# Finer-grained first loads and splits for the opening two encode units, with the start-up semaphores and the bias load re-gated to match

A Trainium2 kernel in raw Bass, reviewed for correctness before it was run.

## The reference

~~~python
import numpy as np
import jax
import jax.numpy as jnp
def _softmax(x, axis=-1):
    return jax.nn.softmax(x, axis=axis)
def _gelu(x):
    return jax.nn.gelu(x, approximate=True)
def _silu(x):
    return jax.nn.silu(x)
def _sigmoid(x):
    return jax.nn.sigmoid(x)
def _layernorm(x, axis=-1, eps=1e-05):
    m = jnp.mean(x, axis=axis, keepdims=True)
    v = jnp.var(x, axis=axis, keepdims=True)
    return (x - m) / jnp.sqrt(v + eps)
def _scatter_add(tgt, idx, src, axis=0):
    return tgt.at[idx].add(src)
def _segment_sum(src, seg, n):
    return jax.ops.segment_sum(src, seg, n)
kernel_name = 'mk_rec_standalone_d1_rec_r8_5fa24f'
def setup_inputs(seed: int=0):
    np.random.seed(seed)
    _w = jnp.asarray
    def _rec_inputs():
        import jax
        import jax.numpy as jnp
        _rk = jax.random.key(seed)
        r_x = -0.000520686 + 1.00062 * jax.random.normal(jax.random.fold_in(_rk, 1), (2048, 2, 1024), jnp.float32)
        return r_x
    r_x = _rec_inputs()
    def _L0_rec_setup():
        import jax, jax.numpy as jnp
        import numpy as np
        B, L, D, F = (1024, 2, 1024, 4096)
        key = jax.random.key(seed)
        k1, k2, k3 = jax.random.split(key, 3)
        scale = 1.0 / np.sqrt(D)
        x = jax.random.normal(k1, (B, L, D), dtype=jnp.float32)
        W_enc = jax.random.normal(k2, (L, D, F), dtype=jnp.float32) * scale
        b_enc = jnp.zeros((F,), dtype=jnp.float32)
        W_dec = jax.random.normal(k3, (L, F, D), dtype=jnp.float32) * scale
        b_dec = jnp.zeros((L, D), dtype=jnp.float32)
        return {'x': x, 'W_enc': W_enc, 'b_enc': b_enc, 'W_dec': W_dec, 'b_dec': b_dec}
    _L0_rec_all = _L0_rec_setup()
    _L0_rec_in = {k: v for k, v in _L0_rec_all.items() if k in ('W_enc', 'b_enc', 'W_dec', 'b_dec')}
    del _L0_rec_all
    return {'r_x': r_x, 'L0_rec_W_enc': _L0_rec_in['W_enc'], 'L0_rec_b_enc': _L0_rec_in['b_enc'], 'L0_rec_W_dec': _L0_rec_in['W_dec'], 'L0_rec_b_dec': _L0_rec_in['b_dec']}
def reference(r_x, L0_rec_W_enc, L0_rec_b_enc, L0_rec_W_dec, L0_rec_b_dec):
    import jax
    import jax.numpy as jnp
    def _L0_rec_ref(x, W_enc, b_enc, W_dec, b_dec):
        import jax, jax.numpy as jnp
        import numpy as np
        B, L, D, F = (1024, 2, 1024, 4096)
        f = jax.nn.relu(jnp.einsum('bld,ldf->bf', x, W_enc) + b_enc)
        x_hat = jnp.einsum('bf,lfd->bld', f, W_dec) + b_dec
        return x_hat
    y = _L0_rec_ref(r_x, L0_rec_W_enc, L0_rec_b_enc, L0_rec_W_dec, L0_rec_b_dec)
    return y
_drawn_inputs = setup_inputs
def setup_inputs(seed=0):
    import zlib
    import numpy as np
    out = dict(_drawn_inputs(seed))
    spreads = {'L0_rec_b_enc': (0.0, 0.1), 'L0_rec_b_dec': (0.0, 0.1)}
    factors = {}
    for name, (base, spread) in spreads.items():
        noise = np.random.default_rng([zlib.crc32(name.encode()), seed]).standard_normal(out[name].shape)
        drawn = base * np.exp(spread * noise) if base else spread * noise
        out[name] = jnp.asarray(drawn.astype(out[name].dtype))
    for name, factor in factors.items():
        out[name] = (out[name] * factor).astype(out[name].dtype)
    return out
~~~

## The kernel before

This version passed the check below.

~~~python
from contextlib import ExitStack
import concourse.bass as bass
from concourse import mybir
P = 128
ROWS, LAYERS, WIDTH, F = 2048, 2, 1024, 4096
D = LAYERS * WIDTH
N = 512
BLOCKS = ROWS // N
ROW_TILES = N // P
K_TILES = D // P
GROUP = 8
GROUPS = F // P // GROUP
CHUNKS = D // N
UNIT = K_TILES * P
DEC_TILES = UNIT // N
X_TILES = UNIT // N
X_UNITS = K_TILES // X_TILES
PER_CHUNK = GROUP // DEC_TILES
ENC_UNITS = GROUP
DEC_UNITS = CHUNKS * PER_CHUNK
G_UNITS = ENC_UNITS + DEC_UNITS
B_UNITS = GROUPS * G_UNITS
RAW = 2
SLOTS = 2
LATENT_BANKS = 2
OUT_BANKS = ROW_TILES
QUARTERS = 4
def build(nc, xT, w_enc, b_enc, w_dec, b_dec, out):
    f32, f32r = mybir.dt.float32, mybir.dt.float32r
    ALU, ACT = mybir.AluOpType, mybir.ActivationFunctionType
    with ExitStack() as ctx:
        def sb(name, shape, dt=f32):
            return ctx.enter_context(nc.sbuf_tensor(name, shape, dt))
        def sem(name):
            return ctx.enter_context(nc.semaphore(name))
        x_hi = sb("x_hi", [P, K_TILES, N], f32r)
        x_lo = sb("x_lo", [P, K_TILES, N], f32r)
        f_hi = sb("f_hi", [P, GROUP, N], f32r)
        f_lo = sb("f_lo", [P, GROUP, N], f32r)
        w_hi = sb("w_hi", [P, SLOTS, UNIT], f32r)
        w_lo = sb("w_lo", [P, SLOTS, UNIT], f32r)
        w_raw = sb("w_raw", [P, RAW, UNIT])
        x_raw = sb("x_raw", [P, UNIT])
        latent = sb("latent", [P, LATENT_BANKS, N])
        out_sum = sb("out_sum", [P, ROW_TILES, D])
        b_dec_rows = sb("b_dec_rows", [P, D])
        b_enc_cols = sb("b_enc_cols", [P, F // P])
        latent_ps = [ctx.enter_context(nc.psum_tensor(f"latent_ps{i}", [P, N], f32))
                     for i in range(LATENT_BANKS)]
        out_ps = [ctx.enter_context(nc.psum_tensor(f"out_ps{i}", [P, N], f32)) for i in range(OUT_BANKS)]
        x_first_loaded = [sem(f"x_first_loaded{i}") for i in range(2 * X_UNITS)]
        w_first_loaded = [sem(f"w_first_loaded{i}") for i in range(QUARTERS)]
        w_loaded = [sem(f"w_loaded{i}") for i in range(RAW)]
        x_loaded = sem("x_loaded")
        b_enc_loaded = sem("b_enc_loaded")
        b_dec_loaded = sem("b_dec_loaded")
        out_stored = sem("out_stored")
        last_stored = sem("last_stored")
        first_hi_made = sem("first_hi_made")
        first_split = sem("first_split")
        w_hi_made = sem("w_hi_made")
        w_split = sem("w_split")
        x_hi_made = sem("x_hi_made")
        x_split = sem("x_split")
        quarters = sem("quarters")
        latent_made = sem("latent_made")
        latent_split = sem("latent_split")
        out_added = sem("out_added")
        out_free = sem("out_free")
        def unit(b, g, i):
            return b * B_UNITS + g * G_UNITS + i
        def raw_free(u):
            return u - RAW + 1
        def quarter_used(u, q):
            return u * QUARTERS + q + 1
        def unit_used(u):
            return quarter_used(u, QUARTERS - 1)
        def tiles_added(b, g, c):
            return ((b * GROUPS + g) * CHUNKS + c) * ROW_TILES + OUT_BANKS
        def x_part(buf, c):
            return buf[:, c * X_TILES:(c + 1) * X_TILES, :].rearrange("p k n -> p (k n)")
        HALF, QUARTER = UNIT // 2, UNIT // QUARTERS
        def first_pieces():
            for q in range(QUARTERS):
                w = slice(q * QUARTER, (q + 1) * QUARTER)
                for h in range(2):
                    x = slice(h * HALF, (h + 1) * HALF)
                    yield (x_part(x_hi, q)[:, x], x_part(x_lo, q)[:, x], out_sum[:, q, x],
                           xT[0, q, :, x], x_first_loaded[2 * q + h], h == 1)
                    if h == 0:
                        yield (w_hi[:, :, w], w_lo[:, :, w], w_raw[:, :, w],
                               w_enc[0:SLOTS, :, w].rearrange("t p n -> p t n"), w_first_loaded[q], False)
        block = ctx.enter_context(nc.Block())
        @block.sync
        def _(sp):
            def load_pair(b, g, i, w, n):
                for s in range(RAW):
                    sp.wait_ge(w_split, raw_free(unit(b, g, i + s)))
                    sp.dma_start(w_raw[:, s, :], w[g * GROUP + n * RAW + s, :, :],
                                 max_dma_last_dim=UNIT * 4).then_inc(w_loaded[s], 16)
            def load_group(b, g, after_first):
                with sp.Fori(after_first, ENC_UNITS // RAW) as n:
                    load_pair(b, g, n * RAW, w_enc, n)
                with sp.Fori(0, DEC_UNITS // RAW) as n:
                    load_pair(b, g, n * RAW + ENC_UNITS, w_dec, n)
            for _, _, raw, source, arrival, _ in first_pieces():
                sp.dma_start(raw, source).then_inc(arrival, 16)
            load_group(0, 0, 1)
            with sp.Fori(1, GROUPS) as g:
                load_group(0, g, 0)
            with sp.Fori(1, BLOCKS) as b:
                with sp.Fori(0, GROUPS) as g:
                    load_group(b, g, 0)
            for c in range(CHUNKS):
                for r in range(ROW_TILES):
                    sp.wait_ge(out_added, tiles_added(BLOCKS - 1, GROUPS - 1, c) + r + 1)
                    rows = slice((BLOCKS - 1) * N + r * P, (BLOCKS - 1) * N + (r + 1) * P)
                    cols = slice(c * N, (c + 1) * N)
                    sp.dma_start(out[rows, cols], out_sum[:, r, cols]).then_inc(last_stored, 16)
            sp.wait_ge(last_stored, 16 * CHUNKS * ROW_TILES)
        @block.gpsimd
        def _(pool):
            pool.sem_inc(out_free, 1)
            pool.wait_ge(first_split, QUARTERS)
            pool.dma_start(b_dec_rows[:, :], b_dec.partition_broadcast(P)).then_inc(b_dec_loaded, 16)
            with pool.Fori(0, BLOCKS - 1) as b:
                rows = out[bass.ds(b * N, N), :].rearrange("(r p) d -> p r d", p=P)
                for c in range(CHUNKS):
                    cols = slice(c * N, (c + 1) * N)
                    pool.wait_ge(out_added, tiles_added(b, GROUPS - 1, c + 1))
                    pool.dma_start(rows[:, :, cols], out_sum[:, :, cols]).then_inc(out_stored, 16)
                pool.wait_ge(out_stored, b * (16 * CHUNKS) + 16 * CHUNKS)
                pool.sem_inc(out_free, 1)
        @block.scalar
        def _(act):
            def make_w_hi(b, g, i):
                s, r = i % SLOTS, i % RAW
                act.wait_ge(w_loaded[r], (unit(b, g, i) - r) * (16 // RAW))
                act.wait_ge(quarters, unit_used(unit(b, g, i) - SLOTS))
                act.activation(w_hi[:, s, :], w_raw[:, r, :], ACT.Copy).then_inc(w_hi_made, 1)
            def make_latent(b, g, i):
                s = i % LATENT_BANKS
                act.wait_ge(quarters, unit_used(unit(b, g, i)))
                act.wait_ge(latent_split, (b * GROUPS + g) * GROUP + i + 1)
                bias = b_enc_cols[:, bass.ds(g * GROUP + i, 1)]
                act.activation(latent[:, s, :], latent_ps[s][:, :], ACT.Relu, bias=bias)
                act.activation(f_hi[:, i, :], latent_ps[s][:, :], ACT.Relu, bias=bias)\
                    .then_inc(latent_made, 1)
            def load_x(b, c):
                if c > 0:
                    act.wait_ge(x_split, (b - 1) * X_UNITS + c)
                act.dma_start(x_raw[:, :], xT[b, c, :, :], max_dma_last_dim=UNIT * 4).then_inc(x_loaded, 16)
            def make_x_hi(b, c):
                act.wait_ge(x_loaded, (b - 1) * (16 * X_UNITS) + 16 * (c + 1))
                act.activation(x_part(x_hi, c), x_raw[:, :], ACT.Copy).then_inc(x_hi_made, 1)
            def group(b, g, prepare_x=False, ends=False):
                for i in range(G_UNITS):
                    if not (ends and i + SLOTS >= G_UNITS):
                        make_w_hi(b, g, i + SLOTS)
                    if i < ENC_UNITS:
                        make_latent(b, g, i)
                    if prepare_x:
                        c, odd = divmod(i - ENC_UNITS, PER_CHUNK)
                        if i == 0:
                            load_x(b + 1, 0)
                        elif c >= 0 and not odd:
                            make_x_hi(b + 1, c)
                        elif 0 <= c < X_UNITS - 1:
                            load_x(b + 1, c + 1)
            act.dma_start(b_enc_cols[:, :], b_enc[:, :]).then_inc(b_enc_loaded, 16)
            for hi, _, raw, _, arrival, _ in first_pieces():
                act.wait_ge(arrival, 16)
                act.activation(hi, raw, ACT.Copy).then_inc(first_hi_made, 1)
            act.wait_ge(b_enc_loaded, 16)
            with act.Fori(0, BLOCKS - 1) as b:
                with act.Fori(0, GROUPS - 1) as g:
                    group(b, g)
                group(b, GROUPS - 1, prepare_x=True)
            with act.Fori(0, GROUPS - 1) as g:
                group(BLOCKS - 1, g)
            group(BLOCKS - 1, GROUPS - 1, ends=True)
        @block.vector
        def _(dve):
            def subtract(lo, raw, hi):
                return dve.tensor_tensor(lo, raw, hi.bitcast(f32), ALU.subtract)
            def make_w_lo(b, g, i):
                s, r = i % SLOTS, i % RAW
                dve.wait_ge(w_hi_made, unit(b, g, i) - SLOTS + 1)
                subtract(w_lo[:, s, :], w_raw[:, r, :], w_hi[:, s, :]).then_inc(w_split, 1)
            def split_latent(b, g, i):
                dve.wait_ge(latent_made, (b * GROUPS + g) * GROUP + i + 1)
                subtract(f_lo[:, i, :], latent[:, i % LATENT_BANKS, :], f_hi[:, i, :]).then_inc(latent_split, 1)
            def split_x(b, c):
                dve.wait_ge(x_hi_made, (b - 1) * X_UNITS + c + 1)
                subtract(x_part(x_lo, c), x_raw[:, :], x_part(x_hi, c)).then_inc(x_split, 1)
            def add_chunk(b, g, c, first):
                u = unit(b, g, ENC_UNITS + (c + 1) * PER_CHUNK - 1)
                cols = slice(c * N, (c + 1) * N)
                if first and c == 0:
                    dve.wait_ge(out_free, b + 1)
                for r in range(ROW_TILES):
                    dve.wait_ge(quarters, quarter_used(u, r))
                    onto = b_dec_rows[:, cols] if first else out_sum[:, r, cols]
                    dve.tensor_tensor(out_sum[:, r, cols], out_ps[r][:, :], onto, ALU.add)\
                        .then_inc(out_added, 1)
            def group(b, g, first=False, prepare_x=False, ends=False):
                for i in range(G_UNITS):
                    c, odd = divmod(i - ENC_UNITS, PER_CHUNK)
                    if c >= 0 and odd:
                        add_chunk(b, g, c, first)
                    if not (ends and i + SLOTS >= G_UNITS):
                        make_w_lo(b, g, i + SLOTS)
                    if i < ENC_UNITS:
                        split_latent(b, g, i)
                    elif prepare_x and not odd:
                        split_x(b + 1, c)
            dve.sem_inc(latent_split, LATENT_BANKS)
            dve.sem_inc(out_added, OUT_BANKS)
            for n, (hi, lo, raw, _, _, ends_quarter) in enumerate(first_pieces()):
                dve.wait_ge(first_hi_made, n + 1)
                split = subtract(lo, raw, hi)
                if ends_quarter:
                    split.then_inc(first_split, 1)
                elif n == 3 * QUARTERS - 2:
                    split.then_inc(w_split, SLOTS)
            dve.wait_ge(b_dec_loaded, 16)
            with dve.Fori(0, BLOCKS - 1) as b:
                group(b, 0, first=True)
                with dve.Fori(1, GROUPS - 1) as g:
                    group(b, g)
                group(b, GROUPS - 1, prepare_x=True)
            group(BLOCKS - 1, 0, first=True)
            with dve.Fori(1, GROUPS - 1) as g:
                group(BLOCKS - 1, g)
            group(BLOCKS - 1, GROUPS - 1, ends=True)
        @block.tensor
        def _(pe):
            def products(ps, a_hi, a_lo, b_hi, b_lo, start, stop):
                pe.matmul(ps, a_hi, b_hi, start=start, stop=False)
                pe.matmul(ps, a_hi, b_lo, start=False, stop=False)
                return pe.matmul(ps, a_lo, b_hi, start=False, stop=stop)
            def encode_quarter(j, q):
                for k in range(q * X_TILES, (q + 1) * X_TILES):
                    w = slice(k * P, (k + 1) * P)
                    last = products(latent_ps[j][:, :], w_hi[:, j, w], w_lo[:, j, w],
                                    x_hi[:, k, :], x_lo[:, k, :], k == 0, k == K_TILES - 1)
                return last
            def encode(b, g, i, j, first_block):
                pe.wait_ge(w_split, unit(b, g, i) + 1)
                if j == 0 and not first_block:
                    pe.wait_ge(x_split, b * X_UNITS)
                pe.wait_ge(latent_made, (b * GROUPS + g) * GROUP + i - LATENT_BANKS + 1)
                for q in range(QUARTERS):
                    last = encode_quarter(j, q)
                last.then_inc(quarters, QUARTERS)
            def decode(b, g, c, h):
                pe.wait_ge(w_split, unit(b, g, ENC_UNITS + c * PER_CHUNK + h) + 1)
                for r in range(ROW_TILES):
                    if h == 0:
                        pe.wait_ge(out_added, tiles_added(b, g, c) - OUT_BANKS + r + 1)
                    for t in range(DEC_TILES):
                        ft = h * DEC_TILES + t
                        if r == 0:
                            pe.wait_ge(latent_split, (b * GROUPS + g) * GROUP + ft + 1 + LATENT_BANKS)
                        w, rows = slice(t * N, (t + 1) * N), slice(r * P, (r + 1) * P)
                        last = products(out_ps[r][:, :], f_hi[:, ft, rows], f_lo[:, ft, rows],
                                        w_hi[:, h, w], w_lo[:, h, w], ft == 0, ft == GROUP - 1)
                    last.then_inc(quarters, 1)
            def group(b, g, after_first=0, first_block=False):
                with pe.Fori(after_first, ENC_UNITS // SLOTS) as n:
                    for j in range(SLOTS):
                        encode(b, g, n * SLOTS + j, j, first_block)
                with pe.Fori(0, CHUNKS) as c:
                    for h in range(PER_CHUNK):
                        decode(b, g, c, h)
            for q, j in ((0, 0), (0, 1), (1, 0), (1, 1), (2, 0), (3, 0), (2, 1), (3, 1)):
                pe.wait_ge(first_split, q + 1)
                last = encode_quarter(j, q)
                if q == QUARTERS - 1:
                    last.then_inc(quarters, QUARTERS)
            group(0, 0, after_first=1, first_block=True)
            with pe.Fori(1, GROUPS) as g:
                group(0, g, first_block=True)
            with pe.Fori(1, BLOCKS) as b:
                with pe.Fori(0, GROUPS) as g:
                    group(b, g)
def kernel(r_x, L0_rec_W_enc, L0_rec_b_enc, L0_rec_W_dec, L0_rec_b_dec):
    import numpy as np
    import concourse.bacc as bacc
    from concourse.bass_utils import run_bass_kernel_spmd
    def packed(a):
        return np.ascontiguousarray(a)
    x = np.asarray(r_x).reshape(BLOCKS, N, X_UNITS, X_TILES, P)
    we = np.asarray(L0_rec_W_enc).reshape(K_TILES, P, F // P, P)
    wd = np.asarray(L0_rec_W_dec).transpose(1, 0, 2).reshape(GROUPS, PER_CHUNK, DEC_TILES, P, CHUNKS, N)
    arrays = {
        "xT": packed(x.transpose(0, 2, 4, 3, 1)).reshape(BLOCKS, X_UNITS, P, UNIT),
        "w_enc": packed(we.transpose(2, 1, 0, 3)).reshape(GROUPS * ENC_UNITS, P, UNIT),
        "b_enc": packed(np.asarray(L0_rec_b_enc).reshape(F // P, P).T),
        "w_dec": packed(wd.transpose(0, 4, 1, 3, 2, 5)).reshape(GROUPS * DEC_UNITS, P, UNIT),
        "b_dec": packed(np.asarray(L0_rec_b_dec).reshape(D)),
    }
    nc = bacc.Bacc("TRN2", target_bir_lowering=False, num_devices=1)
    args = [nc.dram_tensor(name, a.shape, mybir.dt.from_np(a.dtype), kind="ExternalInput").ap()
            for name, a in arrays.items()]
    args.append(nc.dram_tensor("x_hat", [ROWS, D], mybir.dt.float32, kind="ExternalOutput").ap())
    build(nc, *args)
    got = run_bass_kernel_spmd(nc, [arrays], core_ids=[0])
    return got.results[0]["x_hat"].reshape(ROWS, LAYERS, WIDTH)
~~~

## The change

The opening of the kernel is cut into ten pieces (four of one k-tile, then six of two) instead of four quarters, so that the TensorEngine can start after the first 128-column weight slice and its single x tile have arrived and been split. Each piece is one weight load followed by one x load, and `first_split` now counts pieces. The first two latent tiles alternate piece by piece and then finish one after the other, so that the ScalarEngine can evacuate the first while the second is still running. The broadcast load of the decoder bias is held back behind later weight traffic so that it does not compete with the opening loads.

~~~diff
--- before.py
+++ after.py
@@ -23,8 +23,9 @@
 RAW = 2
 SLOTS = 2
 LATENT_BANKS = 2
 OUT_BANKS = ROW_TILES
+FIRST = [(k, k + 1) for k in range(X_TILES)] + [(k, k + 2) for k in range(X_TILES, K_TILES, 2)]
 QUARTERS = 4
 def build(nc, xT, w_enc, b_enc, w_dec, b_dec, out):
     f32, f32r = mybir.dt.float32, mybir.dt.float32r
     ALU, ACT = mybir.AluOpType, mybir.ActivationFunctionType
@@ -47,10 +48,10 @@
         b_enc_cols = sb("b_enc_cols", [P, F // P])
         latent_ps = [ctx.enter_context(nc.psum_tensor(f"latent_ps{i}", [P, N], f32))
                      for i in range(LATENT_BANKS)]
         out_ps = [ctx.enter_context(nc.psum_tensor(f"out_ps{i}", [P, N], f32)) for i in range(OUT_BANKS)]
-        x_first_loaded = [sem(f"x_first_loaded{i}") for i in range(2 * X_UNITS)]
-        w_first_loaded = [sem(f"w_first_loaded{i}") for i in range(QUARTERS)]
+        w_first_loaded = [sem(f"w_first_loaded{i}") for i in range(len(FIRST))]
+        x_first_loaded = [sem(f"x_first_loaded{i}") for i in range(len(FIRST))]
         w_loaded = [sem(f"w_loaded{i}") for i in range(RAW)]
         x_loaded = sem("x_loaded")
         b_enc_loaded = sem("b_enc_loaded")
         b_dec_loaded = sem("b_dec_loaded")
@@ -78,19 +79,16 @@
         def tiles_added(b, g, c):
             return ((b * GROUPS + g) * CHUNKS + c) * ROW_TILES + OUT_BANKS
         def x_part(buf, c):
             return buf[:, c * X_TILES:(c + 1) * X_TILES, :].rearrange("p k n -> p (k n)")
-        HALF, QUARTER = UNIT // 2, UNIT // QUARTERS
         def first_pieces():
-            for q in range(QUARTERS):
-                w = slice(q * QUARTER, (q + 1) * QUARTER)
-                for h in range(2):
-                    x = slice(h * HALF, (h + 1) * HALF)
-                    yield (x_part(x_hi, q)[:, x], x_part(x_lo, q)[:, x], out_sum[:, q, x],
-                           xT[0, q, :, x], x_first_loaded[2 * q + h], h == 1)
-                    if h == 0:
-                        yield (w_hi[:, :, w], w_lo[:, :, w], w_raw[:, :, w],
-                               w_enc[0:SLOTS, :, w].rearrange("t p n -> p t n"), w_first_loaded[q], False)
+            for n, (k, end) in enumerate(FIRST):
+                w = slice(k * P, end * P)
+                yield (w_hi[:, :, w], w_lo[:, :, w], w_raw[:, :, w],
+                       w_enc[0:SLOTS, :, w].rearrange("t p n -> p t n"), w_first_loaded[n])
+                c, x = k // X_TILES, slice(k % X_TILES * N, (k % X_TILES + end - k) * N)
+                yield (x_part(x_hi, c)[:, x], x_part(x_lo, c)[:, x], out_sum[:, c, x],
+                       xT[0, c, :, x], x_first_loaded[n])
         block = ctx.enter_context(nc.Block())
         @block.sync
         def _(sp):
             def load_pair(b, g, i, w, n):
@@ -102,9 +100,9 @@
                 with sp.Fori(after_first, ENC_UNITS // RAW) as n:
                     load_pair(b, g, n * RAW, w_enc, n)
                 with sp.Fori(0, DEC_UNITS // RAW) as n:
                     load_pair(b, g, n * RAW + ENC_UNITS, w_dec, n)
-            for _, _, raw, source, arrival, _ in first_pieces():
+            for _, _, raw, source, arrival in first_pieces():
                 sp.dma_start(raw, source).then_inc(arrival, 16)
             load_group(0, 0, 1)
             with sp.Fori(1, GROUPS) as g:
                 load_group(0, g, 0)
@@ -120,9 +118,9 @@
             sp.wait_ge(last_stored, 16 * CHUNKS * ROW_TILES)
         @block.gpsimd
         def _(pool):
             pool.sem_inc(out_free, 1)
-            pool.wait_ge(first_split, QUARTERS)
+            pool.wait_ge(w_split, 2 * SLOTS)
             pool.dma_start(b_dec_rows[:, :], b_dec.partition_broadcast(P)).then_inc(b_dec_loaded, 16)
             with pool.Fori(0, BLOCKS - 1) as b:
                 rows = out[bass.ds(b * N, N), :].rearrange("(r p) d -> p r d", p=P)
                 for c in range(CHUNKS):
@@ -167,9 +165,9 @@
                             make_x_hi(b + 1, c)
                         elif 0 <= c < X_UNITS - 1:
                             load_x(b + 1, c + 1)
             act.dma_start(b_enc_cols[:, :], b_enc[:, :]).then_inc(b_enc_loaded, 16)
-            for hi, _, raw, _, arrival, _ in first_pieces():
+            for hi, _, raw, _, arrival in first_pieces():
                 act.wait_ge(arrival, 16)
                 act.activation(hi, raw, ACT.Copy).then_inc(first_hi_made, 1)
             act.wait_ge(b_enc_loaded, 16)
             with act.Fori(0, BLOCKS - 1) as b:
@@ -215,14 +213,14 @@
                     elif prepare_x and not odd:
                         split_x(b + 1, c)
             dve.sem_inc(latent_split, LATENT_BANKS)
             dve.sem_inc(out_added, OUT_BANKS)
-            for n, (hi, lo, raw, _, _, ends_quarter) in enumerate(first_pieces()):
+            for n, (hi, lo, raw, _, _) in enumerate(first_pieces()):
                 dve.wait_ge(first_hi_made, n + 1)
                 split = subtract(lo, raw, hi)
-                if ends_quarter:
+                if n % 2 == 1:
                     split.then_inc(first_split, 1)
-                elif n == 3 * QUARTERS - 2:
+                elif n == 2 * len(FIRST) - 2:
                     split.then_inc(w_split, SLOTS)
             dve.wait_ge(b_dec_loaded, 16)
             with dve.Fori(0, BLOCKS - 1) as b:
                 group(b, 0, first=True)
@@ -238,10 +236,10 @@
             def products(ps, a_hi, a_lo, b_hi, b_lo, start, stop):
                 pe.matmul(ps, a_hi, b_hi, start=start, stop=False)
                 pe.matmul(ps, a_hi, b_lo, start=False, stop=False)
                 return pe.matmul(ps, a_lo, b_hi, start=False, stop=stop)
-            def encode_quarter(j, q):
-                for k in range(q * X_TILES, (q + 1) * X_TILES):
+            def encode_part(j, k_tiles):
+                for k in k_tiles:
                     w = slice(k * P, (k + 1) * P)
                     last = products(latent_ps[j][:, :], w_hi[:, j, w], w_lo[:, j, w],
                                     x_hi[:, k, :], x_lo[:, k, :], k == 0, k == K_TILES - 1)
                 return last
@@ -249,11 +247,9 @@
                 pe.wait_ge(w_split, unit(b, g, i) + 1)
                 if j == 0 and not first_block:
                     pe.wait_ge(x_split, b * X_UNITS)
                 pe.wait_ge(latent_made, (b * GROUPS + g) * GROUP + i - LATENT_BANKS + 1)
-                for q in range(QUARTERS):
-                    last = encode_quarter(j, q)
-                last.then_inc(quarters, QUARTERS)
+                encode_part(j, range(K_TILES)).then_inc(quarters, QUARTERS)
             def decode(b, g, c, h):
                 pe.wait_ge(w_split, unit(b, g, ENC_UNITS + c * PER_CHUNK + h) + 1)
                 for r in range(ROW_TILES):
                     if h == 0:
@@ -272,12 +268,15 @@
                         encode(b, g, n * SLOTS + j, j, first_block)
                 with pe.Fori(0, CHUNKS) as c:
                     for h in range(PER_CHUNK):
                         decode(b, g, c, h)
-            for q, j in ((0, 0), (0, 1), (1, 0), (1, 1), (2, 0), (3, 0), (2, 1), (3, 1)):
-                pe.wait_ge(first_split, q + 1)
-                last = encode_quarter(j, q)
-                if q == QUARTERS - 1:
+            apart = len(FIRST) - 4
+            order = [(n, j) for n in range(apart) for j in range(SLOTS)]
+            order += [(n, j) for j in range(SLOTS) for n in range(apart, len(FIRST))]
+            for n, j in order:
+                pe.wait_ge(first_split, n + 1)
+                last = encode_part(j, range(*FIRST[n]))
+                if n == len(FIRST) - 1:
                     last.then_inc(quarters, QUARTERS)
             group(0, 0, after_first=1, first_block=True)
             with pe.Fori(1, GROUPS) as g:
                 group(0, g, first_block=True)
~~~

## The check

The check is the build for the chip, then a run in the instruction-level simulator with its race detector on. The run must end, and the outputs must be finite and agree with the reference within bounds. The ways it can end:

A. it passes
B. a data race: two accesses to the same memory (SBUF, PSUM or DRAM) that nothing orders, a PSUM bank conflict among them
C. a semaphore race: a wait that different increments can meet, or an increment or clear that is not ordered with a wait and can change what the wait sees
D. deadlock or hang: instructions wait on each other for ever, whether the build finds the cycle, the simulator stops, or the run times out
E. NaN or inf turns up in an output or on the way
F. wrong values: finite, but they differ from the reference by more than the check allows
G. a read of memory that was never written or still holds another tile's data, or an access out of bounds
H. the build refuses the kernel: no space, an operand or instruction that the hardware rules do not allow, or a check of the builder such as low-precision accumulation
I. the chip stops the program with an error

## The review, before the run

**Highest risk: the new gate on the bias load.** GpSimd now runs `pool.wait_ge(w_split, 2 * SLOTS)`, a wait for 4, before the DMA that raises `b_dec_loaded`. `w_split` has two sources, both on the VectorEngine.
- The start-up loop runs `split.then_inc(w_split, SLOTS)` once, at n = 2*10-2 = 18. That gives 2.
- `make_w_lo` adds 1 per unit. It is called only inside `group(...)`.

Between them in the Vector stream stands the unchanged `dve.wait_ge(b_dec_loaded, 16)`. Vector therefore needs the bias before it can raise `w_split` to 3. GpSimd needs `w_split` at 4 before it will issue the bias load. No other engine increments either semaphore.

The old gate was `first_split >= QUARTERS`, which Vector met entirely before its bias wait, so no cycle existed.

**How the other engines stop.**
- SP loads units 2 and 3 (waits for 1 and 2 pass), then waits for `w_split >= 3` for unit 4.
- ACT makes `w_hi` for units 2 and 3 and latents 0 and 1 (`latent_split` starts at 2). It then waits for `w_loaded[0] >= 32`, which unit 4 would give.
- PE finishes both opening tiles (`quarters` = 8), then waits in `encode` for `w_split >= 3`.
- All five streams stand still with `w_split` at 2 and `b_dec_loaded` at 0.

**Start-up pieces.**
- `FIRST` has 10 entries covering k = 0..15 once. No two-tile entry crosses an x unit, since they start at 4, 6, 8, 10, 12 and 14.
- The x slice is `k % X_TILES * N` up to `(k % X_TILES + end - k) * N`. For (6, 8) that is 1024:2048 of unit 1, correct.
- The 20 pieces alternate w, x. n = 18 is the last weight piece and is even, so the `elif` is reached.
- Odd n gives ten `first_split` increments. PE's largest wait is 10.
- ACT raises `first_hi_made` 20 times, and Vector's wait for n + 1 ends at 20.
- Each load has its own semaphore, `w_first_loaded[n]` or `x_first_loaded[n]`, waited at 16. There are 38 semaphores in all.

**Ordering of buffers in the opening.**
- `w_raw` and `out_sum` (x staging) are written by SP's DMA, read by ACT after `arrival`, and read by Vector after `first_hi_made`. The reload of `w_raw` waits for `w_split`, raised on the last weight split, so it is safe.
- PE reads `w_hi`, `w_lo`, `x_hi` and `x_lo` after `first_split >= n + 1`. That follows the x split of piece n and the weight split before it in the same Vector queue.
- ACT's rewrite of `w_hi` slot 0 waits for `quarters >= 4`, and of slot 1 for 8.

**PSUM.** Tiles j = 0 and 1 use separate banks. `start` is set only at k = 0 and `stop` at k = 15, and each j walks n upwards, so accumulation is right. Both increment `quarters` by 4 at n = 9, with j = 0 first.

**Steady state.** `encode_part(j, range(K_TILES))` issues the same 48 matmuls as the four quarters did and increments by 4. `decode`, the x reload and the stores are untouched.

**Numerics and layout.** The three-product split and the host packing are unchanged. The uneven pieces keep the k order.

The place that deserves the least trust is `pool.wait_ge(w_split, 2 * SLOTS)` read against `dve.wait_ge(b_dec_loaded, 16)`.

Chances: A 2%, B 1%, C 1%, D 94%, E 0.5%, F 0.5%, G 0.5%, H 0.5%, I 0%.
Forecast: D.

## The result

The version deadlocked.

~~~text
DeadlockException: Deadlock detected!
simulate(): machine quiescent with 5 timeline(s) still parked — deadlock:
  core 0 I-1396: parked on SemWait { wait: SyncWait { sync_type: semaphore, id: 124, ant_name: Some("b_dec_loaded"), wait_mode: sem_ge_imm, wait_value: Some(16), wait_reg: None }, receive_overhead_ns: 11 }
  core 0 I-2415: parked on SemWait { wait: SyncWait { sync_type: semaphore, id: 130, ant_name: Some("w_split"), wait_mode: sem_ge_reg, wait_value: None, wait_reg: Some("PE_tmp_2411") }, receive_overhead_ns: 12 }
  core 0 I-3299: parked on SemWait { wait: SyncWait { sync_type: semaphore, id: 130, ant_name: Some("w_split"), wait_mode: sem_ge_reg, wait_value: None, wait_reg: Some("SP_tmp_79") }, receive_overhead_ns: 0 }
  core 0 I-3336: parked on SemWait { wait: SyncWait { sync_type: semaphore, id: 120, ant_name: Some("w_loaded0"), wait_mode: sem_ge_reg, wait_value: None, wait_reg: Some("Activation_tmp_532") }, receive_overhead_ns: 4 }
  core 0 I-350: parked on SemWait { wait: SyncWait { sync_type: semaphore, id: 130, ant_name: Some("w_split"), wait_mode: sem_ge_imm, wait_value: Some(4), wait_reg: None }, receive_overhead_ns: 8 }
  Core 0: PL waits for DVE, DVE waits for PL.
  The program has branches, so an instruction said to be still to come may never run.
  Core 0: PL is stuck at I-350 (DMACopy, kernel.py:123): w_split (Sem130) is 2 and must be >= 4. DVE I-1405 (TensorTensor, kernel.py:183) would add 1, but comes 3 instructions after I-1396, where DVE is stuck; 93 more instructions would add to it.
  Core 0: DVE is stuck at I-1396 (RegisterMove, just before kernel.py:183): b_dec_loaded (Sem124) is 0 and must be >= 16. PL I-350 (DMACopy, kernel.py:123) would add 16, but PL is stuck at it.
  Core 0: PE is stuck at I-2415 (RegisterAlu, just before kernel.py:237): w_split (Sem130) is 2 and must be >= 3. DVE I-1405 (TensorTensor, kernel.py:183) would add 1, but comes 3 instructions after I-1396, where DVE is stuck; 93 more instructions would add to it.
  Core 0: ACT is stuck at I-3336 (FusedRegOps, just before kernel.py:138): w_loaded0 (Sem120) is 16 and must be >= 32. SP I-86 (DMACopy, kernel.py:97) adds 16 on each pass of its loop, and SP is stuck in that loop at I-3299; 5 more instructions would add to it.
  Core 0: SP is stuck at I-3299 (FusedRegOps, just before kernel.py:97): w_split (Sem130) is 2 and must be >= 3. DVE I-1405 (TensorTensor, kernel.py:183) would add 1, but comes 3 instructions after I-1396, where DVE is stuck; 93 more instructions would add to it.
~~~

## The repair

A later version passed the same check. Against the failing version:

~~~diff
--- before.py
+++ after.py
@@ -195,6 +195,7 @@
                 u = unit(b, g, ENC_UNITS + (c + 1) * PER_CHUNK - 1)
                 cols = slice(c * N, (c + 1) * N)
                 if first and c == 0:
+                    dve.wait_ge(b_dec_loaded, 16)
                     dve.wait_ge(out_free, b + 1)
                 for r in range(ROW_TILES):
                     dve.wait_ge(quarters, quarter_used(u, r))
@@ -221,7 +222,6 @@
                     split.then_inc(first_split, 1)
                 elif n == 2 * len(FIRST) - 2:
                     split.then_inc(w_split, SLOTS)
-            dve.wait_ge(b_dec_loaded, 16)
             with dve.Fori(0, BLOCKS - 1) as b:
                 group(b, 0, first=True)
                 with dve.Fori(1, GROUPS - 1) as g:
~~~

## Which parts matter

Each of these was run through the same check:

- only the part of the repair at lines 198 to 198 (from `dve.wait_ge(out_free, b + 1)`) of the failing version: deadlocked, as before
- only the part of the repair at lines 224 to 224 (from `dve.wait_ge(b_dec_loaded, 16)`) of the failing version: failed with a data race ("RaceCondition: Single-core race (core 0) / READ(b_dec_rows) without proper synchronization with prior op WRITE(b_dec_rows) that updates b_dec_loaded to 16, but this READ only waited on b_dec_loaded >= 0. The prior op is SDMA packets on SWDGE queue 0 (qPoolDynamic) engines 0,1,2,3,4,5,6,7,8,9,10,11,12,13,14,15 (#0 on engine 0). / Prior Instruction I-350 :  PL DMACopy wait:S[w_split]>=4 out=[dt.float32@b_dec_rows_set:[[2048, 128], [1, 2048]]] in=[dt.float32@b_dec_set:[[0, 128], [1, 2048]]] queue=qPoolDynamic mode=Copy oob_is_err=True cce_op=AluOpType.bypas")

## Why

**The two lines.** GpSimd's stream holds, in this order, `pool.wait_ge(w_split, 2 * SLOTS)` and then the DMA into `b_dec_rows` with `.then_inc(b_dec_loaded, 16)`. Vector's stream holds, in this order, the opening split loop, `dve.wait_ge(b_dec_loaded, 16)`, and then `group(b, 0, first=True)`, whose `make_w_lo` calls raise `w_split`.

The change rewrote the first line. The second was already there and was not touched.

**The arithmetic.** In the opening loop `w_split` rises once, by `SLOTS` = 2, at n = 2 * 10 - 2 = 18. GpSimd waits for 4. The two missing increments come from `make_w_lo` for units 2 and 3, and both stand after Vector's bias wait.

Vector waits for GpSimd's DMA, and GpSimd waits for Vector's later increments. The tool prints this: `w_split (Sem130) is 2 and must be >= 4`, `b_dec_loaded (Sem124) is 0 and must be >= 16`, and "PL waits for DVE, DVE waits for PL".

The old gate, `first_split >= QUARTERS`, was met entirely by increments that Vector makes before its bias wait, so there was no cycle.

**The other three engines are victims.**
- PE waits for `w_split >= 3` in `encode` of unit 2.
- SP waits for `w_split >= 3` before it reloads a `w_raw` slot for unit 4, since `raw_free(4)` = 3.
- ACT waits for `w_loaded0 >= 32`, the load of unit 4, which SP has not issued.

**The repair.** It moves Vector's bias wait to `add_chunk`, under `if first and c == 0`, directly ahead of the first use of `b_dec_rows`. In `group` that call comes at i = 9, since `divmod(9 - 8, 2)` gives c = 0 with odd = 1. The trips i = 0 and i = 1 have by then run `make_w_lo` for units 2 and 3, so `w_split` has reached 4 and GpSimd can issue the load.

**Both halves are needed.**
- Adding the later wait while keeping the early one still deadlocked, because the early wait still stands ahead of `make_w_lo`.
- Deleting the early wait alone ended in a race on `b_dec_rows`. The cycle was gone, but so was the only order between GpSimd's write and Vector's read; the tool says that the read "only waited on b_dec_loaded >= 0".

The move is a cure and does not merely silence the check. The read is still ordered after the full increment of 16, and the reads for later chunks follow the wait in Vector's own stream. In later blocks the wait is already satisfied, as nothing clears `b_dec_loaded`.

**Lines with no part in it.** `FIRST`, the new piece order, `encode_part` and the per-piece semaphores stay unchanged in the passing version. The gate on `w_split`, which is half of the cycle, stays unchanged too. Putting the gate back on something the opening loop alone completes, such as `first_split >= len(FIRST)`, should also break the cycle (not run). The runs say nothing about whether delaying the bias load makes the kernel faster.

## On a chip

Yes: the five streams wait for semaphore counts that only each other's later instructions would complete, so a chip would hang as well, which rests on the code's order of waits and increments. The Trainium skill's page "Debugging Trainium Hangs" names an unsatisfiable set of semaphore waits as a cause of kernel hangs; no run on a chip is shown.

## The review in hindsight

The review was right in the letter and in the cause. The deciding step was to list every source of `w_split` with its place in Vector's stream: 2 from the opening loop, and the rest from `make_w_lo` "called only inside `group(...)`". It then noticed that the unchanged `dve.wait_ge(b_dec_loaded, 16)` lies between them.

That line appears in the diff only as context, so reading just the changed lines would not have been enough. The review also compared the old gate and said why that one had no cycle.

Its predicted stopping points match the tool's values: `w_split` at 2, `b_dec_loaded` at 0, SP and PE waiting for 3, and ACT waiting for 32 on `w_loaded[0]`. Its finding that the new start-up pieces are sound is borne out by the repaired version, which keeps them and passes.

## What to carry to other kernels

When a wait is moved to a different semaphore or a higher count, list each increment that it needs and where that increment stands in its own engine's stream. Then look for any wait ahead of those increments that depends on the engine being gated, unchanged lines included. If such a wait guards a buffer, check whether the buffer's first use comes after those increments and whether anything in between relies on the wait, before moving it down to that use; do not drop it while it is what orders the use. Here deleting it exchanged the deadlock for a data race, and adding a later copy while keeping the early one still deadlocked.
